# A change to a kernel

A Trainium2 kernel in raw Bass. Each change is traced through the code before it is run; then its result is given, and at the end why.

## The inputs

From the reference program:

~~~python
kernel_name = 'mk_recurrent_d4_jaxref_r8_752bb3'
~~~

The reference program's inputs, by name, type and shape:

~~~text
L0_attn_query: float32 [4, 1024, 128]
L0_attn_in_proj_w: float32 [384, 128]
L0_attn_out_proj_w: float32 [128, 128]
L0_ffn_W_r: float32 [128, 128]
L0_ffn_W_k: float32 [128, 128]
L0_ffn_W_v: float32 [128, 128]
L0_ffn_mu_r: float32 [128]
L0_ffn_mu_k: float32 [128]
L1_attn_Wq: float32 [128, 128]
L1_attn_bq: float32 [128]
L1_attn_Wk: float32 [128, 128]
L1_attn_bk: float32 [128]
L1_attn_Wv: float32 [128, 128]
L1_attn_bv: float32 [128]
L1_attn_Wo: float32 [128, 128]
L1_attn_bo: float32 [128]
L1_ffn_Wg: float32 [128, 8]
L1_ffn_bg: float32 [8]
L1_ffn_W1: float32 [8, 128, 256]
L1_ffn_b1: float32 [8, 256]
L1_ffn_W2: float32 [8, 256, 128]
L1_ffn_b2: float32 [8, 128]
L2_attn_Wq: float32 [128, 128]
L2_attn_bq: float32 [128]
L2_attn_Wk: float32 [128, 128]
L2_attn_bk: float32 [128]
L2_attn_Wv: float32 [128, 128]
L2_attn_bv: float32 [128]
L2_attn_Wo: float32 [128, 128]
L2_attn_bo: float32 [128]
L2_attn_W1: float32 [128, 512]
L2_attn_b1: float32 [512]
L2_attn_W2: float32 [512, 128]
L2_attn_b2: float32 [128]
L2_attn_g1: float32 [128]
L2_attn_beta1: float32 [128]
L2_attn_g2: float32 [128]
L2_attn_beta2: float32 [128]
L2_ffn_gate_w: float32 [128, 8]
L2_ffn_gate_b: float32 [8]
L2_ffn_w1: float32 [8, 128, 512]
L2_ffn_b1: float32 [8, 512]
L2_ffn_w2: float32 [8, 512, 128]
L2_ffn_b2: float32 [8, 128]
L3_attn_ln_w: float32 [128]
L3_attn_ln_b: float32 [128]
L3_attn_in_proj_w: float32 [644, 128]
L3_attn_conv_w: float32 [384, 4]
L3_attn_conv_b: float32 [384]
L3_attn_dt_bias: float32 [4]
L3_attn_A_log: float32 [4]
L3_attn_Dvec: float32 [4]
L3_attn_rms_w: float32 [256]
L3_attn_out_proj_w: float32 [128, 256]
L3_ffn_wqkv: float32 [2, 128, 1536]
L3_ffn_q_scale: float32 [2, 64]
L3_ffn_k_scale: float32 [2, 64]
L3_ffn_wo: float32 [2, 512, 128]
L3_ffn_ln_g: float32 [2, 128]
L3_ffn_ln_b: float32 [2, 128]
L3_ffn_w1: float32 [2, 128, 682]
L3_ffn_b1: float32 [2, 682]
L3_ffn_w2: float32 [2, 341, 128]
L3_ffn_b2: float32 [2, 128]
~~~

## The kernel

This version passes the check below. Parts that the changes do not touch are left out, as marked.

~~~python
from contextlib import ExitStack, contextmanager
import numpy as np
import concourse.bass as bass
from concourse import mybir
F32 = mybir.dt.float32
BF16 = mybir.dt.bfloat16
U32 = mybir.dt.uint32
ALU = mybir.AluOpType
ACT = mybir.ActivationFunctionType
AX = mybir.AxisListType
B, T, C = 4, 1024, 128
P = 128
NT = T // P
HALF = 512
NH, DH = 16, 8
# ... lines 16 to 31 left out
def row(v):
    return np.broadcast_to(np.asarray(v).reshape(1, -1), (P, np.asarray(v).size))
# ... lines 34 to 54 left out
def weights_of(i):
# ... lines 56 to 93 left out
    for d in range(2):
# ... lines 95 to 97 left out
        l3 += [(f"l3_wqkv{d}", g["L3_ffn_wqkv"][d][:, LOCAL]), (f"l3_qs{d}", halves(g["L3_ffn_q_scale"][d])),
# ... lines 99 to 101 left out
               (f"l3_w2{d}", kblocks(g["L3_ffn_w2"][d])), (f"l3_b2{d}", row(g["L3_ffn_b2"][d]))]
# ... lines 103 to 111 left out
def constants():
    q, k = np.arange(P)[:, None], np.arange(P)[None, :]
# ... lines 114 to 119 left out
    d = np.arange(C) % DH // 2
    ang = np.arange(T)[None, :] * (10000.0 ** (-2.0 * d / DH))[:, None]
    sign = np.where(np.arange(C) % 2 == 0, -1.0, 1.0)[:, None]
    parts += [("rope_cos", np.cos(ang)), ("rope_sin", sign * np.sin(ang))]
    near = (k >= q % 64) & (k <= q % 64 + 64)
# ... lines 125 to 131 stand in the diff
MASKS = "later_qk"
def local_tables():
    D, W = 64, 64
    half = np.arange(0, D, 2)
    fr = np.arange(T)[:, None] / 10000.0 ** (half / D)[None, :]
    sc = ((half + 0.4 * D) / (1.4 * D))[None, :] ** ((np.arange(T) - T // 2) / (W // 2))[:, None]
# ... lines 138 to 140 left out
class Net:
    def __init__(self, nc, ctx):
        self.nc, self.ctx = nc, ctx
        self.stale_next, self.sems_before = [], None
        self.early = {n: ctx.enter_context(nc.semaphore(n)) for n in ("w_experts", "w_switch", "w_last", "v_low", "v_high", "x_landed", "x_stored", "ctx_landed", "xn_landed",
# ... lines 146 to 152 left out
        S = {n: sems.enter_context(self.nc.semaphore(f"{kind}_{n}_{self.n}")) for n in names}
        self.stale, before = self.stale_next, self.sems_before
# ... lines 155 to 164 left out
    def tmp(self, name, shape, dt=F32):
        return self.mem.enter_context(self.nc.sbuf_tensor(f"{name}_{self.n}", shape, dt))
# ... lines 167 to 171 left out
def weave(*streams):
    heads = [[next(s, None), s] for s in streams]
    while True:
# ... lines 175 to 177 left out
        first = min(left, key=lambda h: h[0])
        first[0] = next(first[1], None)
def keep_clock(net, bank, n):
    for _ in range(n):
        net.nc.tensor.matmul(bank, net.ident_bf, net.ident_bf.unsqueeze(1).broadcast_to([P, 4, P]), start=True, stop=True)
# ... lines 183 to 196 left out
def layer_norm(net, src, dst_tok=None, dst_ch=None, gamma=None, beta=None):
    nc = net.nc
    with net.phase("ln", ["stat", "var", "std", "rstd", "norm", "turned"]) as (S, blk):
        st = net.tmp("st", [P, NT, 6])
        mv = net.tmp("mv", [P, NT, 2])
        std = net.tmp("std", [P, NT])
        rstd = net.tmp("rstd", [P, NT])
        out = net.tmp("nrm", [P, NT, C]) if dst_tok is None else dst_tok
        turn = net.psum("turn", [P, 2, HALF])
        with blk as block:
# ... lines 207 to 210 left out
            def _(dve):
# ... lines 212 to 217 left out
                nc.vector.tensor_scalar(std[:, :], mv[:, :, 1], EPS, None, ALU.add).then_inc(S["var"], 1)
                dve.wait_ge(S["std"], 1)
                nc.vector.reciprocal(rstd[:, :], std[:, :]).then_inc(S["rstd"], 1)
                dve.wait_ge(S["rstd"], 1)
# ... lines 222 to 225 left out
            def _(act):
                act.wait_ge(S["var"], NT + 1)
                nc.scalar.activation(std[:, :], std[:, :], ACT.Sqrt).then_inc(S["std"], 1)
# ... lines 229 to 249 left out
        net.qs = [kept(f"qs{i}", [P, 2, GH, HALF], BF16) for i in range(2)]
        net.ks = [kept(f"ks{i}", [P, GH, T], BF16) for i in range(2)]
        net.prob = kept("prob", [P, PROBS, GH, HALF])
        net.vst = kept("vst", [P, 2, NT, GH, 32])
        net.mhalf = kept("mhalf", [P, 2, GH, 4, 2])
        net.mrow = kept("mrow", [P, 2, GH * 4])
        net.neg = kept("neg", [GH * 4, 2, 3, P], BF16)
        net.nrest = kept("nrest", [GH * 4, P])
        net.osb = kept("osb", [P, 2, HALF])
        net.rec = kept("rec", [P, 4, GH])
        net.small = kept("ffn_small", [P, small])
# ... lines 261 to 272 left out
class Projection:
    names = ["product", "s", "value", "sum", "p1", "r1", "p2", "p3", "vmm", "vout", "ones", "k_first", "k_second", "q_first", "q_second", "k_landed", "k_landed2", "first",
             "second", "k_others", "ones1"]
    def __init__(self, net, src_ch, w, bias=None, bias_s=None, rope=False):
        self.net, self.src_ch, self.w, self.bias, self.bias_s, self.rope = net, src_ch, w, bias, bias_s, rope
# ... lines 278 to 286 left out
        self.S, self.pa, self.pb, self.pv = S, pa, pb, pv
    def tensor(self, pe):
        nc, S, w = self.net.nc, self.S, self.w
# ... lines 290 to 305 left out
    def vector(self, dve):
        net, nc, S, bias, bias_s = self.net, self.net.nc, self.S, self.bias, self.bias_s
# ... lines 308 to 326 left out
        for i in range(2):
# ... lines 328 to 333 left out
            else:
                nc.vector.tensor_tensor(dst, src, bias["v"].unsqueeze(1).broadcast_to([P, 4, C]), ALU.add).then_inc(S["vout"], 1)
    def scalar(self, act):
        nc, S, part = self.net.nc, self.S, self.part
# ... lines 338 to 357 left out
        net, nc, S, part = self.net, self.net.nc, self.S, self.part
# ... lines 359 to 378 left out
        net, S = self.net, self.S
# ... lines 380 to 382 left out
    def load_queries(self, queue, i):
        net, S = self.net, self.S
        cs = slice(i * HALF, (i + 1) * HALF)
        queue.wait_ge(S[("q_first", "q_second")[i]], 48)
        for r in range(3):
            queue.dma_start(net.qs[0][24 * r:24 * r + 24, i, :, :],
                            net.q_scr[0, 0:GH, :, :, cs].rearrange("h a d t -> (a d) h t")).then_inc(S[("first", "second")[i]], 16)
    def keys(self, sp, i):
        net, S = self.net, self.S
# ... lines 392 to 403 left out
        net, S, part = self.net, self.S, self.part
# ... lines 405 to 431 left out
class Arrival:
    names = ["stat", "var", "std", "rstd", "norm", "sum", "p1", "r1", "p2", "p3", "kept"]
    ready = ("var", NT + 1)
    def __init__(self, net, row, before, src, nrm, dst_ch, memory, w, bias=None, bias_s=None, rope=False, pause=0.0, at=1.0):
        self.net, self.row, self.before, self.src, self.nrm, self.dst_ch = net, row, before, src, nrm, dst_ch
        self.w, self.bias, self.bias_s, self.rope, self.pause, self.first = w, bias, bias_s, rope, pause, at
        self.ta, self.tb, self.rest, self.part, self.st, self.mv, self.std, self.rstd = memory
# ... lines 439 to 456 left out
        self.A, self.S, self.place, self.maxima = A, S, place, maxima
    def normalise(self, dve):
        nc, S, src, st, mv = self.net.nc, self.S, self.src, self.st, self.mv
# ... lines 460 to 469 left out
        nc.vector.tensor_scalar(self.std, mv[:, :, 1], EPS, None, ALU.add).then_inc(S["var"], 1)
# ... lines 471 to 483 left out
        nc, S, A, place, w = self.net.nc, self.S, self.A, self.place, self.w
# ... lines 485 to 500 left out
        net, nc, S, bias = self.net, self.net.nc, self.S, self.bias
# ... lines 502 to 537 left out
        nc, S, part = self.net.nc, self.S, self.part
# ... lines 539 to 557 left out
        nc, S, part = self.net.nc, self.S, self.part
# ... lines 559 to 582 left out
        net, S, part = self.net, self.S, self.part
# ... lines 584 to 610 left out
        nc, S, src, st, mv, va = self.net.nc, self.S, self.src, self.st, self.mv, self.va
# ... lines 612 to 664 left out
        self.row, self.src, self.dst = row, src, dst
# ... lines 666 to 671 left out
        self.A, self.S, self.place = A, S, place
# ... lines 673 to 684 left out
class Departure:
    names = ["silu", "gated", "new", "saved"]
    def __init__(self, net, row, x, g, ch, w, bias=None, out=None, ready=None, inside=None, before=None, dst=None):
        self.net, self.row, self.x, self.g, self.ch, self.w, self.bias, self.out = net, row, x, g, ch, w, bias, out
        self.ready, self.inside, self.before, self.dst = ready, inside, before, dst
# ... lines 690 to 700 left out
        self.A, self.S, self.place = A, S, place
# ... lines 702 to 734 left out
    def gpsimd(self, pool):
        for n in range(2):
            yield self.out_at + 2.0 + 2.0 * n
            pool.wait_ge(self.A["mx_used"], self.place["out_mm", self.row, n])
            ts = slice(4 * n, 4 * n + 4)
# ... lines 740 to 744 left out
            self.net.nc.gpsimd.tensor_tensor(self.x[:, ts, :], self.x[:, ts, :], self.g[:, ts, :], ALU.add).then_inc(self.S["new"], 1)
# ... lines 746 to 762 left out
def attention_layer(net, mode, scale, proj, ffns, arrivals=(), departures=()):
# ... lines 764 to 788 left out
        row = []
# ... lines 790 to 796 left out
        fills.append(sorted(row, key=lambda f: f[2] > HALF) if e == 0 else row)
# ... lines 798 to 897 left out
    with net.phase("att", names + proj.names + several) as (S, blk):
        net.stale_next = net.stale_next + ffns[-1].used_up
# ... lines 900 to 905 left out
        proj.after = turn_max_at(0) + 1.1
# ... lines 907 to 988 left out
        def maxima(pe):
            for i, (at, kind, e, n) in enumerate(side):
                g, hf = batches[e]
                yield at
                bank = open_bank(pe, kind, e, n)
                if kind == "fill":
                    t, k0, k1, h0, heads, _ = fills[e][n]
                    w = k1 - k0
                    if hf == 0 and n == 0:
                        if g == 0:
                            pe.wait_ge(S["k_landed"], 16 * 3)
                            pe.wait_ge(S["first"], 16 * 3)
                            pe.wait_ge(S["vmm"], 2)
                        else:
                            pe.wait_ge(stack[g % 2], stacked(g))
                    if e < 2 and k1 > HALF and not any(f[2] > HALF for f in fills[0] * e + fills[e][:n]):
                        pe.wait_ge(S["k_landed2"], 16 * 3)
                    if e == 1 and n == 0:
                        pe.wait_ge(S["second"], 16 * 3)
                    masks = max_masks(t, k0, k1)
                    for j in range(heads):
                        last = nc.tensor.matmul(bank[:, j * w:(j + 1) * w], qs[g % 2][0:R, hf, h0 + j, (t - 4 * hf) * P:(t - 4 * hf + 1) * P],
                                                ks[g % 2][0:R, h0 + j, k0:k1], start=True, stop=not masks)
                        for k, (m, a, z, c0, c1) in enumerate(masks):
                            last = nc.tensor.matmul(bank[:, j * w + c0:j * w + c1], net.ident_bf, m[:, a:z], start=False,
                                                    stop=(k == len(masks) - 1))
                    last.then_inc(S["mx_full"], 1)
                elif kind in ARRIVES:
                    arrivals[e - 1].tensor(pe, kind, n, bank).then_inc(S["mx_full"], 1)
                elif kind in DEPARTS:
                    departures[e].tensor(pe, kind, n, bank).then_inc(S["mx_full"], 1)
                elif kind == "max":
                    pe.wait_ge(S["combined"], e + 1)
                    nc.tensor.transpose(bank[0:GH * 4, 0:P], mrow[:, hf, :], net.ident).then_inc(S["mx_full"], 1)
                else:
                    pe.wait_ge(S["o_copied"], e + 1)
                    for j in range(4):
                        last = nc.tensor.transpose(bank[:, j * P:(j + 1) * P], osb[:, hf, j * P:(j + 1) * P], net.ident)
                    last.then_inc(S["mx_full"], 1)
# ... lines 1028 to 1136 left out
def linear_tok(net, src_tok, w, dst_tok, bias=None):
# ... lines 1138 to 1173 left out
def double_norm(net, src, dst_tok, dst_ch, gamma, beta, plain_ch=None, settle=()):
    nc = net.nc
    with net.phase("norms", ["stat", "var", "step", "std", "rstd", "norm", "again", "turned", "ch"]) as (S, blk):
# ... lines 1177 to 1183 left out
        first = net.psum("first", [P, 2, HALF])
        net.stale_next = net.stale_next + [net.early[name] for name, _ in settle]
# ... lines 1186 to 1240 left out
def gate_update(net, g_tok, dst=None):
    nc = net.nc
    with net.phase("gate", ["silu", "product", "sum"]) as (S, blk):
        act_g = net.tmp("act_g", [P, NT, C])
        with blk as block:
# ... lines 1246 to 1256 left out
            def _(dve):
                for i in range(2):
                    ts = slice(4 * i, 4 * i + 4)
# ... lines 1260 to 1263 left out
class RwkvFfn:
# ... lines 1265 to 1267 left out
    def __init__(self, net, out_tok, src_ch, row, last, freed=None):
        self.net, self.out_tok, self.src_ch, self.row, self.last, self.freed, self.used_up = net, out_tok, src_ch, row, last, freed, []
# ... lines 1270 to 1294 left out
        self.S = S
    def transfers(self, sp):
        net, S = self.net, self.S
# ... lines 1298 to 1308 left out
    def vector(self, dve):
        net, nc, S, W, src = self.net, self.net.nc, self.S, self.net.W, self.src_ch
        prev, diff, ka = self.prev, self.diff, self.ka
        first = 1 if self.row == 0 else 0
# ... lines 1313 to 1338 left out
        nc, S = self.net.nc, self.S
# ... lines 1340 to 1348 left out
        nc, S, W = self.net.nc, self.S, self.net.W
# ... lines 1350 to 1384 left out
class Router:
    route_names = ["ff_logits", "ff_soft", "ff_exp", "ff_top", "ff_idx"]
    E = 8
# ... lines 1388 to 1396 left out
        net, S, E = self.net, self.S, self.E
# ... lines 1398 to 1408 left out
        S = self.S
        yield self.route_at + (2.0 if self.row == 0 else 5.6)
        act.wait_ge(S["ff_soft"], self.of("ff_soft", 4))
        self.net.nc.scalar.activation(self.lg, self.lg, ACT.Exp, scale=1.0 / temp).then_inc(S["ff_exp"], 1)
    def route_vector(self, dve, gate_b):
        net, nc, S, E = self.net, self.net.nc, self.S, self.E
# ... lines 1415 to 1454 left out
    def __init__(self, net, out_tok, src_ch, row, last, before=None, freed=None):
        self.net, self.out_tok, self.src_ch, self.row, self.last, self.before, self.freed = net, out_tok, src_ch, row, last, before, freed
# ... lines 1457 to 1489 left out
        S = self.S
# ... lines 1491 to 1494 left out
        self.S = S
# ... lines 1496 to 1507 left out
        net, S = self.net, self.S
# ... lines 1509 to 1516 left out
        net, nc, S, E = self.net, self.net.nc, self.S, self.E
# ... lines 1518 to 1557 left out
                nc.vector.scalar_tensor_tensor(out=self.out_tok[:, t, :], in0=self.bank_of("outp", self.row, u)[:, j * C:(j + 1) * C],
                                               scalar=gate[:, t, e:e + 1], in1=self.out_tok[:, t, :],
                                               op0=ALU.mult, op1=ALU.add).then_inc(S["ff_acc"], 1)
    def scalar(self, act):
        nc, S = self.net.nc, self.S
# ... lines 1563 to 1576 left out
        net, nc, S, W, E = self.net, self.net.nc, self.S, self.net.W, self.E
# ... lines 1578 to 1616 left out
def third_tail(net, arrived, landed, settle):
    nc, W = net.nc, net.W
# ... lines 1619 to 1623 left out
    with net.phase("tail", names) as (S, blk):
# ... lines 1625 to 1630 left out
        std, rstd = (net.tmp(n, [P, NT]) for n in ("std", "rstd"))
# ... lines 1632 to 1636 left out
        net.stale_next = net.stale_next + [net.early["x_stored"]] + [net.early[n] for n in landed] + [net.early[n] for n, _ in settle]
        four = lambda i: slice(4 * i, 4 * i + 4)
        half = lambda i: slice(i * HALF, (i + 1) * HALF)
# ... lines 1640 to 1643 left out
        with blk as block:
# ... lines 1645 to 1749 left out
            def _(dve):
# ... lines 1751 to 1773 left out
                def spread(i):
# ... lines 1775 to 1815 left out
class SwitchFfn(Router):
# ... lines 1817 to 1825 left out
    def __init__(self, net, out_tok, tok, src_ch, bcs, row, last, before=None, dst=None):
# ... lines 1827 to 1831 left out
        E, CAP = self.E, self.CAP
# ... lines 1833 to 1841 left out
        sent = cut.take(2 * E * P)
# ... lines 1843 to 2049 left out
def mamba(net, tables):
    nc, W = net.nc, net.W
    H, D, N = 4, 64, 64
    DI = H * D
    TAPS = 4
    with ExitStack() as keep:
# ... lines 2056 to 2068 left out
        spread = kept("m_spread", [P, H, P])
        ss = kept("m_ss", [P, NT])
        with net.phase("m_proj", ["taps", "zero", "empty", "pre", "padded", "bcmm", "bc", "c_moved", "conv", "silu", "turned", "tok", "zmm", "z", "dtmm", "step",
# ... lines 2072 to 2090 left out
            with blk as block:
# ... lines 2092 to 2108 left out
                def _(pe):
# ... lines 2110 to 2150 left out
                    nc.tensor.matmul(p_rows, flat, net.K("tri"), start=True, stop=True).then_inc(S["cums"], 1)
# ... lines 2152 to 2200 left out
                def _(dve):
# ... lines 2202 to 2244 left out
                    nc.vector.tensor_tensor(spread[0:small, :, :], p_rows.unsqueeze(1).broadcast_to([small, H, P]),
                                            net.K("own_head")[0:small, :].unsqueeze(2).broadcast_to([small, H, P]), ALU.mult).then_inc(S["decay"], 1)
# ... lines 2247 to 2255 left out
        with net.phase("m_scan", ["exp", "dw", "state0", "xdt", "xw", "skip", "skipped", "gated", "sq", "rows", "decay", "gmm", "mt", "inter", "smm",
# ... lines 2257 to 2266 left out
            pr = net.psum("pr", [P, 2, H, P])
# ... lines 2268 to 2272 left out
            with blk as block:
# ... lines 2274 to 2295 left out
                def _(pe):
                    def decay_rows(t):
# ... lines 2298 to 2305 left out
                        ts = slice(t * P, (t + 1) * P)
                        nc.tensor.matmul(pg[:, t % 2, 0:P], bc[:, ts], c_ch[:, ts], start=True, stop=True).then_inc(S["gmm"], 1)
                    decay_rows(0)
                    decay_rows(1)
                    for t in range(NT):
                        ts = slice(t * P, (t + 1) * P)
# ... lines 2312 to 2326 left out
                        nc.tensor.matmul(py[:, t % 2, DI:2 * DI], c_ch[:, ts], state[:, (t + 1) % 2, :], start=True, stop=True).then_inc(S["inter"], 1)
# ... lines 2328 to 2330 left out
                def _(act):
# ... lines 2332 to 2339 left out
                    for t in range(NT):
# ... lines 2341 to 2343 left out
                        for h in range(H):
                            nc.scalar.activation(ex[:, t % 2, h, :], pr[:, t % 2, h, :], ACT.Exp, bias=ncum[:, t, h:h + 1]).then_inc(S["decay"], 1)
# ... lines 2346 to 2388 left out
        with net.phase("m_out", ["step", "std", "normed", "turned", "ch", "mm", "done", "tabs"]) as (S, blk):
# ... lines 2390 to 2393 left out
            with blk as block:
# ... lines 2395 to 2400 left out
                def _(dve):
# ... lines 2402 to 2407 left out
                    dve.wait_ge(S["std"], 1)
                    step(nc.vector.reciprocal(rs[:, :], ss[:, :]))
# ... lines 2410 to 2412 left out
                    for i in range(2):
                        dve.wait_ge(S["mm"], i + 1)
                        nc.vector.tensor_tensor(net.s_tok[:, 4 * i:4 * i + 4, :], po[:, i, :].rearrange("p (t c) -> p t c", t=4),
                                                net.xn_tok[:, 4 * i:4 * i + 4, :], ALU.add).then_inc(S["done"], 1)
                @block.scalar
                def _(act):
                    act.wait_ge(S["step"], 1)
                    nc.scalar.activation(ss[:, :], ss[:, :], ACT.Sqrt).then_inc(S["std"], 1)
# ... lines 2421 to 2438 left out
def local_block(net, d, ahead=()):
    nc, W = net.nc, net.W
    H, D = 8, 64
# ... lines 2442 to 2445 left out
    with ExitStack() as keep:
# ... lines 2447 to 2450 left out
        shifted = [net.early["v_low"], net.early["v_high"]]
        qt = kept("lqt", [P, H // 2, T])
        kt = kept("lkt", [P, H // 2, T])
        rq = kept("lrq", [P, NT * H])
        with net.phase("local", ["x_turned", "x_first", "ch_lo", "ch_hi", "qkmm", "vmm", "sq", "v", "sums", "kstd", "qstd", "prod", "rot", "clamp", "kinv",
# ... lines 2456 to 2462 stand in the diff
            two = lambda a: a.rearrange("p (s c) -> p s c", s=2)
            x = [two(a[:, :, :].rearrange("p t c -> p (t c)")) for a in (net.g_tok, net.v_tok)]
# ... lines 2465 to 2469 left out
            pab, pv, pss, prk = ps[:, :, :, :, :].rearrange("p a s i c -> p a s (i c)"), pt, po[:, 0, :], po[:, 1, :]
            ch = net.xn_ch
            low, high = slice(0, C // 2), slice(C // 2, C)
            placed = [S[f"placed{k}"] for k in range(4)]
            scale = [W(f"l3_qs{d}"), W(f"l3_ks{d}")]
            ksum = NT * H
            def finished(queue, n, s):
                if pairs[n][0] == 1:
                    queue.wait_ge(S["k_unit"], 2 * (n // 2) + s + 1)
                else:
                    queue.wait_ge(S["rot"], 2 * n + s + 1)
            def place(queue, n, s, b):
                m, g, i = pairs[n]
                e, j = divmod(b, 2)
                queue.dma_start((qt, kt)[m][D * e + 32 * s:D * e + 32 * s + 32, 2 * g + j, i * HALF:(i + 1) * HALF],
                                o[32 * b:32 * b + 32, n % 4, s, :]).then_inc(placed[n % 4], 16)
            def shift_values(sp, i):
                a, z = 4 * i, 4 * i + 4
                sp.wait_ge(S["v"], z)
                sp.dma_start(v_e[WINDOW:P, a:z, :], v_l[0:WINDOW, a:z, :]).then_inc(shifted[i], 16)
                z = min(z, NT - 1)
                sp.dma_start(v_e[0:WINDOW, a + 1:z + 1, :], v_l[WINDOW:P, a:z, :]).then_inc(shifted[i], 16)
# ... lines 2492 to 2501 stand in the diff
            norm = [rq[:, t * H:(t + 1) * H].rearrange("p (a e b) -> p a e b", a=2, e=2) for t in range(NT)]
            HC = C // 2
            late = net.ctx_tok
            st = net.tmp("st", [P, NT, 6])
# ... lines 2506 to 2511 stand in the diff
            bank = lambda u, g: ps[:, (u + 1) % 2, g, :, :].rearrange("p i c -> p (i c)")
            hidden = [(c, j) for c in range(2) for j in range(3)]
            with blk as block:
                @block.sync
                def _(sp):
# ... lines 2517 to 2526 left out
                    for k in range(4):
                        sp.wait_ge(placed[k], 128 * 2)
# ... lines 2529 to 2532 left out
                    sp.wait_ge(S["first"], 1)
                    sp.dma_start(late[0:1, 1:4, HC:C], net.xn_tok[P - 1:P, 0:3, HC:C]).then_inc(S["sent"], 16)
                    sp.wait_ge(S["sum"], 4)
                    sp.dma_start(late[1:P, 0:4, HC:C], net.xn_tok[0:P - 1, 0:4, HC:C]).then_inc(S["sent"], 16)
                    sp.wait_ge(S["sent"], 32)
                @block.tensor
                def _(pe):
                    def sums(n):
# ... lines 2541 to 2546 left out
                        for t in range(4):
                            c0 = ksum + 4 * t if m == 1 else (4 * i + t) * H + 4 * g
                            last = nc.tensor.matmul(pss[:, c0:c0 + 4], sq[n % 2][:, 0, t * P:(t + 1) * P], net.K("ones32")[:, 0:P:32],
                                                    start=True, stop=True)
                        last.then_inc(S["sums"], 1)
                    def spread(n):
# ... lines 2553 to 2592 left out
                    def shifts(g):
# ... lines 2594 to 2599 left out
                        last.then_inc(S["shifted"], 1)
# ... lines 2601 to 2621 left out
                    def out_of(c):
# ... lines 2623 to 2627 left out
                        last.then_inc(S["outp"], 1)
                    def scores(t):
# ... lines 2630 to 2634 left out
                        if t in (0, 4):
                            for p in placed:
                                pe.wait_ge(p, 128 if t == 0 else 256)
                        mask = net.local_qk if t > 0 else net.local_qk0
                        for g in range(2):
                            nc.tensor.matmul(ps[:, t % 2, g, :, :], net.ident_bf, mask.unsqueeze(1).broadcast_to([P, 4, P]), start=True, stop=False)
# ... lines 2641 to 2643 left out
                                lo = WINDOW if q0 == 0 else 0
                                last = nc.tensor.matmul(ps[w * WINDOW:(w + 1) * WINDOW, t % 2, g, i, lo:P], qt[D * g:D * g + D, i, q0:q0 + WINDOW],
                                                        kt[D * g:D * g + D, i, q0 - WINDOW + lo:q0 + WINDOW], start=False, stop=(i == 3))
# ... lines 2647 to 2654 stand in the diff
                        if g == 1 and t >= 3:
                            pe.wait_ge(S["sum"], t - 2)
                        if t < 2 and u >= 2:
                            pe.wait_ge(S["copied"], u - 1)
                        for i in range(4):
                            last = nc.tensor.transpose(pt[:, g, i * P:(i + 1) * P], pr[:, g, i, :], net.ident)
                        last.then_inc(S["tp"], 1)
                    def weigh(u):
                        t, g = units[u]
                        pe.wait_ge(S["copied"], u + 1)
                        if u == 0:
                            pe.wait_ge(S["edge"], 1)
                            pe.wait_ge(shifted[0], 32)
                            pe.wait_ge(S["qstd"], 2)
                        if u == 2:
                            pe.wait_ge(S["k_unit"], NT)
                        if t == 4 and g == 0:
                            pe.wait_ge(shifted[1], 32)
                        if g == 0 and t >= 2:
                            pe.wait_ge(S["norm"], t - 1)
                        for i in range(4):
                            h = 2 * i + g
                            for w, v in ((0, v_e), (1, v_l)):
                                last = nc.tensor.matmul(po[w * WINDOW:(w + 1) * WINDOW, t % 2, h * D:(h + 1) * D],
                                                        ptr[:, u % 2, i, w * WINDOW:(w + 1) * WINDOW], v[:, t, h * D:(h + 1) * D],
                                                        start=True, stop=True)
                        last.then_inc(S["o"], 1)
# ... lines 2682 to 2690 left out
                    def project(t):
# ... lines 2692 to 2696 left out
                        for j in range(4):
                            last = nc.tensor.matmul(pt[:, 1, 0:C], och[:, t % 2, j * P:(j + 1) * P], W(f"l3_wo{d}", 4, j),
                                                    start=(j == 0), stop=(j == 3))
                        last.then_inc(S["mm"], 1)
                    scores(0)
# ... lines 2702 to 2718 stand in the diff
                    project(NT - 1)
                    turn_units(0)
# ... lines 2721 to 2730 left out
                def _(act):
                    def norms(n):
                        if pairs[n][0] == 1:
# ... lines 2734 to 2736 left out
                            nc.scalar.activation(rk[:, n // 2 % 2, :], pss[:, ksum:ksum + 16], ACT.Sqrt).then_inc(S["kstd"], 1)
                        elif n % 4 == 3:
                            act.wait_ge(S["sums"], n + 1)
                            cs = slice((n - 3) * H, (n + 1) * H)
                            nc.scalar.activation(rq[:, cs], pss[:, cs], ACT.Sqrt).then_inc(S["qstd"], 1)
                    for i in range(2):
                        act.wait_ge(S["x_turned"], i + 1)
                        nc.scalar.activation(ch[low, i * HALF:(i + 1) * HALF], pv[low, i, :], ACT.Copy).then_inc(S["ch_lo"], 1)
                    for n in range(NT):
# ... lines 2746 to 2753 left out
                        nc.scalar.activation(v_l[:, n, :], pv[:, n % 2, :], ACT.Copy).then_inc(S["v"], 1)
# ... lines 2755 to 2759 left out
                    def channels(t):
                        act.wait_ge(S["turned"], t + 1)
# ... lines 2762 to 2775 stand in the diff
                            act.wait_ge(S["inv"], t - 1)
                        for i in range(4):
                            nc.scalar.activation(pr[:, g, i, :], ps[:, t % 2, g, i, :], ACT.Exp, bias=nm[:, g, i:i + 1],
                                                 scale=norm[t][:, i // 2, g, i % 2:i % 2 + 1],
# ... lines 2780 to 2795 stand in the diff
                            units_ch(1)
                        c0, m = hb[j]
# ... lines 2798 to 2802 left out
                def _(dve):
                    def inverses(n):
                        if pairs[n][0] == 1:
# ... lines 2806 to 2809 left out
                            nc.vector.reciprocal(r, r).then_inc(S["kinv"], 1)
                    def k_units(n):
                        if pairs[n][0] == 1:
                            dve.wait_ge(S["k_spread"], n // 2 + 1)
                            for s in range(2):
                                dve.wait_ge(S["rot"], 2 * n + s + 1)
                                nc.vector.tensor_tensor(o[:, n % 4, s, :], prk[:, :], o[:, n % 4, s, :], ALU.mult).then_inc(S["k_unit"], 1)
                    def inverse_q(i):
# ... lines 2818 to 2821 left out
                        nc.vector.reciprocal(r, r).then_inc(S["small"], 1)
                    nc.vector.memset(ch[high, 0:1], 0.0).then_inc(S["x_first"], 1)
                    for i in range(2):
                        w = min(HALF, T - 1 - i * HALF)
                        dve.wait_ge(S["x_turned"], i + 1)
                        nc.vector.tensor_copy(ch[high, 1 + i * HALF:1 + i * HALF + w], pv[high, i, 0:w]).then_inc(S["ch_hi"], 1)
                    for n, (m, g, i) in enumerate(pairs):
                        cos, sin = (net.tabs[:, 2 * m + k, i * HALF:(i + 1) * HALF] for k in range(2))
                        dve.wait_ge(S["qkmm"], n + 1)
                        if n >= 2:
                            dve.wait_ge(S["rot"], 2 * (n - 1))
                        if n >= 4:
                            dve.wait_ge(placed[n % 4], 128)
# ... lines 2835 to 2847 left out
                    def statistics(ts):
                        for t in ts:
                            dve.wait_ge(S["low"], t + 1)
                            nc.vector.bn_stats(st[:, t, :], late[:, t, :]).then_inc(S["stat"], 1)
                        for t in ts:
                            dve.wait_ge(S["stat"], t + 1)
                            nc.vector.bn_aggr(mv[:, t, :], st[:, t, :]).then_inc(S["var"], 1)
                    def spreads(i):
                        dve.wait_ge(S["var"], 4 * i + 4)
# ... lines 2857 to 2865 stand in the diff
                    def second_half(g):
                        ts = slice(4 + 2 * g, 6 + 2 * g)
                        dve.wait_ge(S["shifted"], g + 1)
                        nc.vector.tensor_copy(late[:, ts, HC:C], shift[g]).then_inc(S["high"], 1)
                        dve.wait_ge(S["high"], g + 1)
                    def maxima(u):
                        t, g = units[u]
                        dve.wait_ge(S["s"], t + 1)
                        if u >= 2:
                            dve.wait_ge(S["exped"], 4 * (u - 1))
                        nc.vector.tensor_reduce(nm[:, g, :], ps[:, t % 2, g, :, :], AX.X, ALU.max, negate=True).then_inc(S["raw"], 1)
                        dve.wait_ge(S["raw"], u + 1)
                        if u % 8 == 0:
                            dve.wait_ge(S["small"], 2 * (u // 8) + 2)
                        m = nm[:, g, :].rearrange("p (a b) -> p a b", a=2)
                        nc.vector.tensor_tensor(m, m, norm[t][:, :, g, :], ALU.mult).then_inc(S["max"], 1)
                    def copies(u):
                        t, g = units[u]
                        dve.wait_ge(S["tp"], u + 1)
                        if u >= 2:
                            dve.wait_ge(S["o"], u - 1)
                        else:
                            dve.wait_ge(placed[1], 256)
                        nc.vector.tensor_copy(ptr[:, g, :, :], four(pt[:, g, :])).then_inc(S["copied"], 1)
                    def normalise(t):
# ... lines 2891 to 2893 left out
                        nc.vector.reciprocal(inv[:, :], den[:, t % 2, :]).then_inc(S["inv"], 1)
# ... lines 2895 to 2898 left out
                        nc.vector.tensor_tensor(heads(o_tok[:, t % 2, :]), heads(po[:, t % 2, :]), inv[:, :].unsqueeze(2).broadcast_to([P, H, D]),
                                                ALU.mult).then_inc(S["norm"], 1)
                    def residual(t):
                        dve.wait_ge(S["mm"], t + 1)
                        nc.vector.tensor_tensor(net.xn_tok[:, t, :], pt[:, 1, 0:C], net.xn_tok[:, t, :], ALU.add).then_inc(S["sum"], 1)
                    maxima(0)
                    maxima(1)
# ... lines 2906 to 2918 stand in the diff
                    normalise(NT - 1)
                    residual(NT - 3)
                    dve.wait_ge(S["sent"], 32)
                    statistics(range(4))
                    spreads(0)
                    residual(NT - 2)
# ... lines 2925 to 2927 left out
                    residual(NT - 1)
# ... lines 2929 to 2932 left out
                    for u, (c, j) in enumerate(hidden):
# ... lines 2934 to 2939 left out
                        if u == 4:
                            dve.wait_ge(S["biased"], 2)
                    for c in range(2):
                        dve.wait_ge(S["outp"], c + 1)
                        nc.vector.tensor_tensor(net.xn_tok[:, 4 * c:4 * c + 4, :], po[:, c, :].rearrange("p (t c) -> p t c", t=4),
                                                net.xn_tok[:, 4 * c:4 * c + 4, :], ALU.add).then_inc(S["new"], 1)
                @block.gpsimd
                def _(pool):
                    nc.gpsimd.memset(v_e[0:WINDOW, 0, :], 0.0).then_inc(S["edge"], 1)
                    for n in range(NT):
                        pool.wait_ge(S["sq"], 2 * n + 2)
                        nc.gpsimd.tensor_tensor(sq[n % 2][:, 0, :], sq[n % 2][:, 0, :], sq[n % 2][:, 1, :], ALU.add).then_inc(S["both"], 1)
                        for s in range(2):
# ... lines 2953 to 2970 stand in the diff
    ctx = ExitStack()
    with ctx:
# ... lines 2973 to 2980 left out
        def W(name, blocks=1, j=0):
            for buf, where in places:
                if name in where:
                    o, n, r = where[name]
                    n //= blocks
                    return buf[0:r, o + j * n:o + (j + 1) * n]
            raise KeyError(name)
        def K(name):
            o, n, r = const_where[name]
            return table[0:r, o:o + n]
        net.W, net.K = W, K
        net.ident, net.rope_cos, net.rope_sin = K("ident"), K("rope_cos"), K("rope_sin")
# ... lines 2993 to 3002 left out
        root = DH ** -0.5
        with early:
# ... lines 3005 to 3012 left out
            with nc.sbuf_tensor("masks", [P, consts.shape[1] - kept_table], F32) as masks:
# ... lines 3014 to 3016 left out
                net.casts = [(bf["ident"][:, :], K("ident"))]
# ... lines 3018 to 3192 left out
~~~

## The check

Each version is built for the chip and then run in the instruction-level simulator with its race detector on. The run must end, and the outputs must be finite and agree with the reference within bounds. A version can fail by a data race, a semaphore race, a deadlock, NaN or inf, wrong values, a read of memory that it has not written, or a refusal by the build. The simulator fills memory that was never written with NaN and refuses most reads of bytes that still belong to an earlier tile.

## Change 1, to the kernel above

~~~diff
--- before.py
+++ after.py
@@ -125,7 +125,7 @@
     masks += [("local_qk", np.where(near, 0.0, -BIG)), ("local_qk0", np.where(near & ((q >= 64) | (k >= 64)), 0.0, -BIG))]
     parts += [("shift", (k == q + 1) * 1.0), ("carry", ((q == P - 1) & (k == 0)) * 1.0), ("tri", (q <= k) * 1.0), ("ones", np.ones((P, P))),
               ("own_tile", (q // 4 == np.arange(8)) * 1.0), ("own_head", (q % 4 == np.arange(4)) * 1.0),
-              ("iota8", row(np.arange(8))), ("iota640", row(np.arange(640))),
+              ("iota8", row(np.arange(8))), ("half", row([-0.5])), ("iota640", row(np.arange(640))),
               ("slot_id", (np.arange(P)[:, None] + 80 * np.arange(8)[None, :]) * 1.0)]
     parts.append(("ones32", (np.arange(P)[:, None] // 32 == np.arange(P)[None, :] // 32) * 1.0))
     return [(n, np.asarray(a, np.float64).astype(np.float32)) for n, a in parts + masks]
@@ -2456,7 +2456,7 @@
                                  "k_spread", "k_unit", "placed0", "placed1", "placed2", "placed3", "small", "both", "edge",
                                  "s", "raw", "max", "exped", "tp", "copied", "o", "inv", "norm", "turned", "ch", "mm", "sum", "low", "first", "sent",
                                  "shifted", "high", "stat", "var", "spread", "std", "rstd", "unit", "unit_t", "in_ch", "hid", "gelu", "gated",
-                                 "biased", "outp", "new"]) as (S, blk):
+                                 "biased", "outp", "new", "root"]) as (S, blk):
             net.stale_next = net.stale_next + shifted
             pairs = [(m, g, i) for i in range(2) for g in range(2) for m in (1, 0)]
             o = net.tmp("o", [P, 4, 2, HALF])
@@ -2492,10 +2492,11 @@
             pair = lambda a: a.rearrange("p (a c) -> p a c", a=2)
             o_tok = pair(net.in_ch[:, :])
             nm = net.tmp("nm", [P, 2, 4])
-            pr, ptr = (o[:, k, :, :].rearrange("p s (i c) -> p s i c", i=4) for k in range(2))
+            pr = net.g_tok[:, :, :].rearrange("p (g i) c -> p g i c", g=2)
+            ptr = o[:, 1, :, :].rearrange("p s (i c) -> p s i c", i=4)
             den = net.tmp("den", [P, 2, H])
             inv = net.tmp("inv", [P, H])
-            och = pair(net.g_tok[:, :, :].rearrange("p t c -> p (t c)"))
+            och = o[:, 0, :, :]
             units = [(t, g) for t in range(NT) for g in range(2)]
             heads = lambda a: a.rearrange("p (h d) -> p h d", h=H)
             four = lambda a: a.rearrange("p (i c) -> p i c", i=4)
@@ -2506,6 +2507,7 @@
             mv = net.tmp("mv", [P, NT, 2])
             std = net.tmp("std", [P, NT])
             rstd = net.tmp("rstd", [P, NT])
+            sq_r = net.tmp("sq_r", [P, 4])[:, :]
             gg = o[:, 2, :, :]
             h = [net.g_tok[:, :, :].rearrange("p t c -> p (t c)"), net.v_tok[:, :, :].rearrange("p t c -> p (t c)"), net.xn_ch[:, :]]
             shift = [ps[:, 0, g, 0, :].rearrange("p (t c) -> p t c", t=2) for g in range(2)]
@@ -2647,8 +2649,6 @@
                         last.then_inc(S["s"], 1)
                     def turn(u):
                         t, g = units[u]
-                        if u == 0:
-                            pe.wait_ge(S["v"], NT)
                         pe.wait_ge(S["exped"], 4 * (u + 1))
                         if g == 0 and t >= 2:
                             pe.wait_ge(S["ch"], t - 1)
@@ -2702,17 +2702,21 @@
                     sums(NT - 1)
                     scores(1)
                     spread(NT - 2)
+                    pe.wait_ge(S["v"], NT)
+                    keep_clock(net, pv[:, 0, :], 6)
                     for t in range(NT):
                         turn(2 * t)
+                        if t >= 1:
+                            weigh(2 * t - 1)
                         turn(2 * t + 1)
                         if t + 2 < NT:
                             scores(t + 2)
-                        weigh(2 * t)
                         if t >= 1:
                             turn_out(t - 1)
-                        weigh(2 * t + 1)
+                        weigh(2 * t)
                         if t >= 2:
                             project(t - 2)
+                    weigh(2 * NT - 1)
                     turn_out(NT - 1)
                     project(NT - 2)
                     shifts(0)
@@ -2762,14 +2766,14 @@
                         if t >= 2:
                             act.wait_ge(S["mm"], t - 1)
                         else:
-                            act.wait_ge(S["rot"], 2 * NT)
+                            act.wait_ge(placed[0], 256)
                         nc.scalar.activation(och[:, t % 2, :], pt[:, 0, :], ACT.Copy).then_inc(S["ch"], 1)
                     for u, (t, g) in enumerate(units):
                         if g == 1 and t >= 2:
                             channels(t - 2)
                         act.wait_ge(S["max"], u + 1)
                         if u == 0:
-                            act.wait_ge(placed[0], 256)
+                            act.wait_ge(S["rot"], 2 * NT - 2)
                         if u >= 2:
                             act.wait_ge(S["tp"], u - 1)
                         if g == 0 and t >= 2:
@@ -2780,16 +2784,13 @@
                                                  accum_out=den[:, t % 2, 2 * i + g:2 * i + g + 1]).then_inc(S["exped"], 1)
                     channels(NT - 2)
                     channels(NT - 1)
-                    def deviations(i):
-                        act.wait_ge(S["spread"], i + 1)
-                        nc.scalar.activation(std[:, 4 * i:4 * i + 4], std[:, 4 * i:4 * i + 4], ACT.Sqrt).then_inc(S["std"], 1)
                     def units_ch(i):
                         act.wait_ge(S["unit_t"], i + 1)
                         nc.scalar.activation(net.in_ch[:, i * HALF:(i + 1) * HALF], pt[:, i, :], ACT.Identity, scale=W(f"l3_lg{d}"),
                                              bias=W(f"l3_lb{d}")).then_inc(S["in_ch"], 1)
-                    deviations(0)
+                    act.wait_ge(S["spread"], 1)
+                    nc.scalar.activation(std[:, 0:4], std[:, 0:4], ACT.Sqrt).then_inc(S["std"], 1)
                     units_ch(0)
-                    deviations(1)
                     act.wait_ge(S["mm"], NT)
                     for u, (c, j) in enumerate(hidden):
                         if u == 2:
@@ -2857,9 +2858,12 @@
                         nc.vector.tensor_scalar(std[:, 4 * i:4 * i + 4], mv[:, 4 * i:4 * i + 4, 1], EPS, None, ALU.add).then_inc(S["spread"], 1)
                     def to_units(i):
                         ts = slice(4 * i, 4 * i + 4)
-                        dve.wait_ge(S["std"], i + 1)
-                        nc.vector.reciprocal(rstd[:, ts], std[:, ts]).then_inc(S["rstd"], 1)
-                        dve.wait_ge(S["rstd"], i + 1)
+                        if i == 0:
+                            dve.wait_ge(S["std"], 1)
+                            nc.vector.reciprocal(rstd[:, ts], std[:, ts]).then_inc(S["rstd"], 1)
+                            dve.wait_ge(S["rstd"], 1)
+                        else:
+                            dve.wait_ge(S["root"], 9)
                         for t in range(4 * i, 4 * i + 4):
                             nc.vector.tensor_scalar(late[:, t, :], late[:, t, :], mv[:, t, 0:1], rstd[:, t:t + 1],
                                                     ALU.subtract, ALU.mult).then_inc(S["unit"], 1)
@@ -2906,13 +2910,13 @@
                     k_units(NT - 2)
                     inverse_q(1)
                     for t in range(NT):
+                        if t + 1 < NT:
+                            maxima(2 * t + 2)
+                        if t >= 3:
+                            residual(t - 3)
+                        copies(2 * t)
                         if t >= 1:
                             normalise(t - 1)
-                        if t >= 3:
-                            residual(t - 3)
-                        if t + 1 < NT:
-                            maxima(2 * t + 2)
-                        copies(2 * t)
                         if t + 1 < NT:
                             maxima(2 * t + 3)
                         copies(2 * t + 1)
@@ -2953,18 +2957,34 @@
                             pool.wait_ge(S["prod"], 4 * n + s + 3)
                             nc.gpsimd.tensor_tensor(o[:, n % 4, s, :], o[:, n % 4, s, :], x[n % 2][:, s, :],
                                                     (ALU.subtract, ALU.add)[s]).then_inc(S["rot"], 1)
+                    def bias(i):
+                        ts = slice(4 * i, 4 * i + 4)
+                        nc.gpsimd.tensor_tensor(net.xn_tok[:, ts, :], net.xn_tok[:, ts, :],
+                                                W(f"l3_b2{d}").unsqueeze(1).broadcast_to([P, 4, C]), ALU.add).then_inc(S["biased"], 1)
                     pool.wait_ge(S["sums"], NT - 1)
                     nc.gpsimd.memset(late[0:1, 0, HC:C], 0.0).then_inc(S["first"], 1)
                     for t in range(NT):
                         pool.wait_ge(S["sum"], t + 1)
                         nc.gpsimd.tensor_copy(late[:, t, 0:HC], net.xn_tok[:, t, 0:HC]).then_inc(S["low"], 1)
+                        if t == NT - 3:
+                            pool.wait_ge(S["sent"], 32)
+                            pool.wait_ge(S["low"], 4)
+                            bias(0)
+                    v, r = std[:, 4:8], rstd[:, 4:8]
+                    pool.wait_ge(S["spread"], 2)
+                    nc.gpsimd.tensor_tensor(r, v, net.K("half").broadcast_to([P, 4]), ALU.pow).then_inc(S["root"], 1)
+                    for k in (1, 5):
+                        pool.wait_ge(S["root"], k)
+                        nc.gpsimd.tensor_tensor(sq_r, r, r, ALU.mult).then_inc(S["root"], 1)
+                        pool.wait_ge(S["root"], k + 1)
+                        nc.gpsimd.tensor_tensor(sq_r, sq_r, v, ALU.mult).then_inc(S["root"], 1)
+                        pool.wait_ge(S["root"], k + 2)
+                        nc.gpsimd.tensor_scalar(sq_r, sq_r, -0.5, 1.5, ALU.mult, ALU.add).then_inc(S["root"], 1)
+                        pool.wait_ge(S["root"], k + 3)
+                        nc.gpsimd.tensor_tensor(r, r, sq_r, ALU.mult).then_inc(S["root"], 1)
                     pool.wait_ge(S["low"], NT)
-                    pool.wait_ge(S["first"], 1)
-                    for i in range(2):
-                        pool.wait_ge(*((S["sent"], 32), (S["shifted"], 2))[i])
-                        ts = slice(4 * i, 4 * i + 4)
-                        nc.gpsimd.tensor_tensor(net.xn_tok[:, ts, :], net.xn_tok[:, ts, :],
-                                                W(f"l3_b2{d}").unsqueeze(1).broadcast_to([P, 4, C]), ALU.add).then_inc(S["biased"], 1)
+                    pool.wait_ge(S["shifted"], 2)
+                    bias(1)
                     pool.wait_ge(S["biased"], 2)
 LAYERS = 4
 def build(nc, x, out, packs, streams, consts, const_where, local):
~~~

### Trace

1. The diff in order.
 - `constants`: a one-column entry `half` holding -0.5.
 - Semaphore `root` is added.
 - `pr` moves from `o[:,0]` to `g_tok`, `och` from `g_tok` to `o[:,0]`, and `ptr` stays in `o[:,1]`.
 - New tile `sq_r` [P,4].
 - `turn` loses its `v` wait, which now stands before the loop with six `keep_clock` matmuls into `pv[:,0,:]`.
 - PE loop: `weigh(2t-1)` goes between the two turns, and `turn_out(t-1)` goes before `weigh(2t)`.
 - ACT: `placed[0]` and `rot` waits are exchanged, and `deviations(1)` is dropped.
 - DVE: `to_units(1)` waits `root` 9, and `normalise` moves behind `copies(2t)`.
 - Pool: `bias(0)` runs at t = 5, a power and Newton sequence fills `rstd[:,4:8]`, and `bias(1)` runs last.

2. `half`: `row([-0.5])` is [128,1], and `net.K("half").broadcast_to([P, 4])` reads it under that name from the table. Growth is 4 bytes there and 16 for `sq_r`. No sum is needed.

3. Does `pr` in `g_tok` meet the rotation scratch `x[0]`? Even n uses `x[0]`, the last being n = 6. Its two pool operations bring `rot` to 14, and ACT waits `2 * NT - 2` = 14 before exp 0. Pool reads `x[0]` only after the `prod` waits, so the DVE writes are ordered too. The later `h[0]` writes wait `mm` 8, behind the last turn. This closes.

4. `och` in `o[:,0]`: slot 0 is used by n = 0 and n = 4, each with 8 placements of 16. `placed[0]` 256 is therefore both, and `channels(0)` waits for it. `channels(t)` for t ≥ 2 waits `mm` t-1, so the half is free.

5. `keep_clock` writes bank `pt[:,0]`. `v` = 8 means ACT has read every value bank, and transpose 0 follows on the same PE. The Trainium skill's TensorE page says that matmuls complete in program order. Turn 1 is covered by the same wait.

6. PE order, pt[:,0]. At t = 1: turn(2), weigh(1), turn(3), scores(3), turn_out(0), weigh(2). Could turn_out(0) overwrite turn(2) before `copies(2)`? DVE now runs copies(2), then normalise(0). A wait for `norm` 1 in turn_out, whose body is left out, would cover it. At t = 7, normalise(6) likewise follows copies(14).

7. pt[:,1]: at t = 2 project(0) follows weigh(4), which waits `copied` 5. Turn(5)'s bank needs `copied` 6, formerly supplied by weigh(5). The opening lines of `project` (2692 to 2696) are left out, so whether they wait `copied` is not known. This stays an open doubt. Turn(5) itself needs copied 4, which weigh(3) before it supplies.

8. Deadlock? Middle trip t = 4: normalise(3) needs weigh(7), issued after turn(8) and needing copied 8 from trip 3. maxima(11) needs exp 9. Exp 9 needs channels(2), hence turn_out(2) from PE trip 3, whose norm 3 was made in DVE trip 3. residual(1) needs project(1), PE trip 3. Last trip t = 7: turn(15) needs sum 5 from residual(4), which DVE issues before copies(14). There is no cycle in the printed waits.

9. `root`: pow gives 1. k = 1 waits 1, 2, 3, 4 and ends at 5. k = 5 waits 5 to 8 and ends at 9. DVE waits 9. r becomes r(1.5 - 0.5·v·r²), the right Newton step, and every pool read of a previous pool result has a wait. `spread` 2 orders `std[:,4:8]`. ACT's only remaining Sqrt there touches `std[:,0:4]`.

10. `bias(0)` rewrites `xn_tok[:, 0:4, :]`. Who still needs the unbiased tiles 0 to 3? The low copies of them are covered by `low` 4, and the two sync DMAs by `sent` 32. Tiles 4 to 7 of `late[..., HC:C]` come through `second_half`, which copies PSUM `shift[g]` written by PE `shifts(g)`. Constants `shift` (k == q + 1) and `carry` (q == P-1, k == 0) show the form: row 0 of a tile is row 127 of the tile before. For g = 0 the tiles are 4 and 5, so row 0 of tile 4 needs row 127 of tile 3.

11. Could that row reach tile 4 otherwise? The sync queue writes `late[0:1, 1:4]` from tiles 0 to 2 and `late[1:P, 0:4]`, only those two for `sent` 32. `second_half(0)` copies the whole of tiles 4:6, row 0 included. So `shifts(0)` must take tile 3 row 127. Its body (2594 to 2599) is left out, but `xn_tok[:,3,HC:C]` is the tile that holds the value.

12. What ordered this before? Old pool code waited `low` NT = 8 first. low 8 needs sum 8, which needs mm 8 from project(7). The printed PE tail is turn_out(7), project(6), shifts(0), and then project(7) later. mm 8 therefore implied that shifts(0) had finished, although the bias line named only `sent`.

13. New code: at t = `NT - 3` = 5 pool has waited `sum` 6, then waits `sent` 32 and `low` 4. sum 6 comes from residual(5) and mm 6, that is project(5), inside loop trip 7. That is before weigh(15), turn_out(7), project(6) and shifts(0). `sent` 32 depends only on sum 4 and `first`. Neither says anything of shifts(0), so pool may write tile 3 while or before PE reads it.

14. Does a later wait close it? `shifted` 2 now stands only before `bias(1)`, after the write. In time the two lie close: residual(5) is issued right after normalise(7), the same event that releases turn_out(7), project(6) and shifts(0). If pool wins, row 0 of tile 4 carries the added `l3_b2`. A missing order is a fault on any schedule for a race detector.

15. Weighing: buffer swaps, Newton counts and loop progress hold on the printed lines. Step 7 is a possible second race in PSUM. The firm fault is `bias(0)` against the PE carry read of `xn_tok` tile 3, which lost the indirect order through `low` 8. The forecast is a data race report, with wrong values only as its consequence.

Verdict before the run: it fails with a data race (chance of passing: 10 in 100).

### Result

The version failed with a data race.

~~~text
RaceCondition: Single-core race (core 0)
READ(xn_tok) without proper synchronization with prior op WRITE(xn_tok) which is Pool instruction #688, but this READ is only synchronized with Pool instructions through #680.
Prior Instruction I-40075 :  PL TensorTensor wait:S[local_low_18]>=4 out=[dt.float32@xn_tok_set:[[1024, 128], [1, 512]]] in=[dt.float32@xn_tok_set:[[1024, 128], [1, 512]], dt.float32@stream_set+4819:[[9232, 128], [0, 4], [1, 128]]] op=AluOpType.add  update:S[local_biased_18]++1
Current Instruction I-39307 :  PE Matmult out=[dt.float32@ps_18_set:[[2048, 128], [1, 64]]] in=[dt.float32@xn_tok_set+448:[[1024, 128], [1, 64]], dt.float32@table_set+2304:[[3485, 128], [1, 128]]] start_tensor_calc=False stop_tensor_calc=True tile_size=(128, 128) tile_position=(0, 0) 
~~~

## Trying a fix

Steps 10 to 14 found this: PE's `xn_tok` read at 448 is tile 3, column 64. Pool's `bias(0)`, the TensorTensor waiting `local_low_18` 4, writes it unordered. `shifted` 1 must precede that write, since `shifts(0)` increments it after its last matmul; `bias(1)` already has `shifted` 2.

~~~diff
--- before.py
+++ after.py
@@ -2970,4 +2970,5 @@
                             pool.wait_ge(S["sent"], 32)
                             pool.wait_ge(S["low"], 4)
+                            pool.wait_ge(S["shifted"], 1)
                             bias(0)
                     v, r = std[:, 4:8], rstd[:, 4:8]
~~~

`shifted` 1 places the carry read before the write and keeps `bias(0)` early. The new risk is a deadlock: PE reaches `shifts(0)` after turn_out(7) and project(6), and no printed wait before it needs `low` 7 or `biased`; its own opening waits are left out, likely `sum`. Other hidden faults could be in step 7's open PSUM doubt or in the Pool power sequence, which runs only later. Chance of passing: 84 in 100.

The patched version passed the check.

The pass confirms that `shifted` 1 orders the carry read before `bias(0)` and that Pool's wait for it closes no deadlock, though the patched version was not run on a chip. The patch cures the fault. It gives up some overlap: Pool's `low` copy of tile 6 now also stands behind `shifts(0)`. Moving `bias(0)` behind the copy of tile 6 would free that one. The forecast's `sum` wait in `shifts` remains a guess at left-out lines.

## Why change 1 failed

The deciding rule is that engines run in parallel and are ordered only through semaphores, which the Trainium skill's architecture page states. Before the change, Pool's wait for `low` 8 protected these lines, through `sum` 8 and `mm` 8 of project(7), which PE issues after `shifts(0)`. A chip is exposed as well: a Pool write that lands first puts the added `l3_b2` into row 0 of tile 4. That was not run on a chip.

The trace in hindsight. Steps 10 to 14 decided it, and they hold. Steps 10, 11 and 13 rested on the left-out body of `shifts`, and step 6 on that of `turn_out`. The open doubt of step 7, `project(0)` overwriting `pt[:,1]` before `copied` 6, stands unchanged in the patched version, which the simulator accepts; some left-out wait likely covers it, and the message does not touch it.

To carry over. When an in-place update is moved ahead of a wait, list every reader of each tile it rewrites, carry reads from a neighbouring tile included, and check which of them the old wait ordered only indirectly.
